# A change to a kernel

A Trainium2 kernel in Tile. Each change is traced through the code before it is run; then its result is given, and at the end why.

## The inputs

From the reference program:

~~~python
kernel_name = 'mk_early_fusion_d2_tok_img256_23ad08'
~~~

The reference program's inputs, by name, type and shape:

~~~text
x: float32 [16, 1, 336, 336]
txt: float32 [16, 128, 256]
L0_tok_conv_w: float32 [4, 1, 2, 2]
L0_tok_conv_b: float32 [4]
L0_tok_wq: float32 [256, 256]
L0_tok_bq: float32 [256]
L0_tok_wk: float32 [256, 256]
L0_tok_bk: float32 [256]
L0_tok_wv: float32 [256, 256]
L0_tok_bv: float32 [256]
L0_tok_wo: float32 [256, 256]
L0_tok_bo: float32 [256]
L0_attn_w_qkv: float32 [768, 256]
L0_attn_b_qkv: float32 [768]
L0_attn_rel_pos: float32 [8, 127]
L0_attn_w_out: float32 [256, 256]
L0_attn_b_out: float32 [256]
L0_ffn_gate_w: float32 [256, 8]
L0_ffn_gate_b: float32 [8]
L0_ffn_W1: float32 [8, 256, 512]
L0_ffn_b1: float32 [8, 512]
L0_ffn_W2: float32 [8, 512, 256]
L0_ffn_b2: float32 [8, 256]
L1_attn_Wk1: float32 [256, 256]
L1_attn_bk1: float32 [256]
L1_attn_Wk2: float32 [256, 64]
L1_attn_bk2: float32 [64]
L1_attn_Wq1: float32 [256, 256]
L1_attn_bq1: float32 [256]
L1_attn_Wq2: float32 [256, 64]
L1_attn_bq2: float32 [64]
L1_attn_Wv: float32 [256, 256]
L1_attn_bv: float32 [256]
L1_attn_ln_w: float32 [256]
L1_attn_ln_b: float32 [256]
L1_attn_Wo: float32 [256, 256]
L1_attn_bo: float32 [256]
L1_ffn_W_ih: float32 [1024, 256]
L1_ffn_W_hh: float32 [1024, 256]
L1_ffn_b_ih: float32 [1024]
L1_ffn_b_hh: float32 [1024]
L1_ffn_W_lin: float32 [2, 256]
L1_ffn_b_lin: float32 [2]
L1_ffn_fw_att: float32 [1, 256]
L1_ffn_bw_att: float32 [1, 256]
~~~

## The kernel

This version passes the check below. Parts that the changes do not touch are left out, as marked.

~~~python
from contextlib import ExitStack
import numpy as np
import concourse.bass as bass
import concourse.tile as tile
from concourse import mybir
from concourse.masks import make_identity
from concourse._compat import with_exitstack
F32 = mybir.dt.float32
AF = mybir.ActivationFunctionType
ALU = mybir.AluOpType
AX = mybir.AxisListType
PSUM = bass.MemoryType.PSUM
D = 256
T = 569
NIMG = 441
NH = 8
E = 8
HID = 512
EPS = 1e-5
PI_BELOW = 3.1415925
ROUND = 12582912.0
NC = 9
COLS = NC * 128
_COL_WIDTHS = [
    ("conv_w", 16), ("conv_b", 4), ("bq", 2), ("bk", 2), ("qb", 2), ("kb", 2),
    ("bk1", 2), ("bq1", 2), ("bk2", 1), ("bq2", 1), ("ln_w", 2), ("ln_b", 2),
    ("freq", 1), ("off", 1), ("isq", NC), ("early", 2),
]
COL = {}
_n = 0
for _name, _w in _COL_WIDTHS:
# ... lines 32 to 39 stand in the diff
REGION = [8 * 128 * len(g) + TILE for g in GROUPS]
TILES = [(2 * 8 * 128 * len(g) + E * (TILE - 1)) // TILE for g in GROUPS]
WPACK = 2 * HID + 4 + 4 * D + D
ROW = {n: i * D for i, n in enumerate(["bv", "bo", "vb", "b_out"])}
NROW = 4 * D
FLOW = {n: i * D for i, n in enumerate(["l1_bv", "l1_bo", "fw", "bw"])}
FLOW["b_lin"] = 4 * D
FLOW["gate_b"] = FLOW["b_lin"] + 2
FLOW["tile_no"] = FLOW["gate_b"] + E
FLOW["region"] = FLOW["tile_no"] + max(TILES)
NFLOW = FLOW["region"] + len(GROUPS) * E
def time_of_rows():
# ... lines 52 to 59 stand in the diff
        tok[at : at + 64] = np.concatenate([544 + np.arange(25), np.full(7, -1), np.arange(32)])
    return seq, tok
UNITS = np.arange(D).reshape(4, 2, 32).transpose(1, 0, 2).reshape(-1)
@with_exitstack
def kernel_body(ctx: ExitStack, tc: tile.TileContext, a: dict, out: bass.AP):
    nc = tc.nc
    NB = out.shape[0]
    NP = NB // 2
    const = ctx.enter_context(tc.tile_pool(name="const", bufs=1))
    ident = const.tile([128, 128], F32, name="ident")
    make_identity(nc, ident)
# ... lines 71 to 73 left out
    nc.scalar.dma_start(flow, a["flow"].to_broadcast([128, NFLOW]))
    mhalf = const.tile([128, NC], F32, name="mhalf")
    nc.vector.memset(mhalf, -0.5)
    def col(name, i=0, lo=0, hi=128):
        return cols[lo:hi, COL[name] + i : COL[name] + i + 1]
    def row(name, n=D, lo=0, hi=128):
        return rows[lo:hi, ROW[name] : ROW[name] + n]
    def frow(name, n=D, at=0):
        return flow[:, FLOW[name] + at : FLOW[name] + at + n]
    first_part = ExitStack()
    hp = first_part.enter_context(tc.tile_pool(name="hp", bufs=1))
    rows = hp.tile([128, NROW], F32, name="rows")
    nc.scalar.dma_start(rows, a["rows"].to_broadcast([128, NROW]))
    H = [hp.tile([128, NC, D], F32, name=f"h{p}") for p in range(NP)]
    for p in range(NP):
        nc.gpsimd.memset(H[p][:, 8, :], 0.0)
# ... lines 90 to 93 left out
    def row_stats(pool, src, n, name, tag="", bufs=2):
        mv = pool.tile([128, n, 2], F32, name=name + "_mv", tag="mv" + tag, bufs=bufs)
        for c in range(n):
            st = pool.tile([128, 6], F32, name=f"{name}_st{c}", tag="st", bufs=4)
            nc.vector.bn_stats(st, src[:, c, :])
            nc.vector.bn_aggr(mv[:, c, :], st)
        rstd = pool.tile([128, n], F32, name=name + "_rstd", tag="rstd" + tag, bufs=bufs)
        nc.gpsimd.tensor_scalar(rstd, mv[:, :, 1], EPS, None, ALU.add)
        nc.gpsimd.tensor_tensor(rstd, rstd, mhalf[:, :n], ALU.pow)
        return mv, rstd
    def norm_rows(pool, src, c, mv, rstd, name, bufs=3, to=None):
        xn = pool.tile([128, D], F32, name=name, tag="xn", bufs=bufs) if to is None else to
        nc.vector.tensor_scalar(
            xn, src[:, c, :], mv[:, c, 0:1], rstd[:, c : c + 1], ALU.subtract, ALU.mult
        )
        return xn
    def normed_columns(pool, psum, p, name, xT_bufs=1, also=None, keep=None):
        xT = pool.tile([128, 2, COLS], F32, name=name + "_xT", tag="xT", bufs=xT_bufs)
        mv, rstd = row_stats(pool, H[p], NC, name)
        for c0 in range(0, NC, 2):
            n = min(2, NC - c0)
            tr = psum.tile([128, 2, 2, 128], F32, name=f"{name}_tr{c0}", tag="tr")
            for j in range(n):
                xn = norm_rows(
                    pool, H[p], c0 + j, mv, rstd, f"{name}_xn{c0 + j}",
# ... lines 119 to 122 left out
                for k in range(2):
                    nc.tensor.transpose(tr[:, j, k, :], xn[:, k * 128 : (k + 1) * 128], ident)
            nc.scalar.copy(
# ... lines 126 to 129 left out
    with ExitStack() as st:
        wp = st.enter_context(tc.tile_pool(name="tok_w", bufs=1))
        wk = st.enter_context(tc.tile_pool(name="tok", bufs=1))
        ps = st.enter_context(tc.tile_pool(name="tok_ps", bufs=2, space=PSUM))
# ... lines 134 to 138 left out
        taps = load_taps(0)
        wq = load_kxn(wp, "tok_wq", 2, D)
        wkk = load_kxn(wp, "tok_wk", 2, D)
        wv = load_kxn(wp, "tok_wv", 2, D)
        wo = load_kxn(wp, "tok_wo", 2, D)
# ... lines 144 to 150 stand in the diff
            nonlocal n_evac
            n_evac += 1
            if n_evac % 2:
                nc.scalar.copy(o, i)
            else:
                nc.vector.tensor_copy(o, i)
        def features(p, s, F):
# ... lines 158 to 160 left out
            for c in range(4):
# ... lines 162 to 170 left out
                pt = ps.tile([128, 4, 128], F32, name=f"ft{b}_{c}", tag="ft", bufs=2)
                for i, (m, k, t0) in enumerate(whole):
                    nc.tensor.transpose(
                        pt[:, i, :112], F[:, s, c, m * 64 : m * 64 + 128], ident[:112, :112]
                    )
                    evac(fT[:, k, t0 : t0 + 110], pt[:, i, :110])
                for i, (m, k, half, t0, n, at) in enumerate(halves):
                    if c % 2 == 0:
                        src = pt[0:64, 0, at : at + n]
                    else:
                        nc.tensor.transpose(
                            pt[0:64, 2 + i, :112], F[:, s, c, m * 64 : m * 64 + 64], ident[:112, :112]
                        )
                        src = pt[0:64, 2 + i, at : at + n]
                    evac(fT[half : half + 64, k, t0 : t0 + n], src)
            return fT
        for p in range(NP):
            F = wk.tile([112, 2, 4, D], F32, name=f"F{p}", tag="F", bufs=1)
            for c in range(4):
                nc.vector.tensor_scalar(
                    F[:, :, c, :], taps[:, :, 0, :], col("conv_w", 4 * c, 0, 112),
                    col("conv_b", c, 0, 112), ALU.mult, ALU.add,
                )
                for i in range(1, 4):
                    nc.vector.scalar_tensor_tensor(
                        F[:, :, c, :], taps[:, :, i, :], col("conv_w", 4 * c + i, 0, 112),
                        F[:, :, c, :], ALU.mult, ALU.add,
# ... lines 198 to 203 stand in the diff
                QT = wk.tile([128, 2, 512], F32, name=f"tQT{b}", tag="QT", bufs=1)
                KT = wk.tile([128, 2, 512], F32, name=f"tKT{b}", tag="KT", bufs=1)
                V = wk.tile([128, 4, D], F32, name=f"tV{b}", tag="V", bufs=1)
                for ec in range(2):
                    for w, dst, bias in ((wq, QT, "bq"), (wkk, KT, "bk")):
                        mm = ps.tile([128, 512], F32, name=f"{bias}mm{b}_{ec}", tag="mm", bufs=3)
                        for k in range(2):
                            nc.tensor.matmul(
                                mm, w[:, k, ec * 128 : (ec + 1) * 128], fT[:, k, :],
                                start=(k == 0), stop=(k == 1),
                            )
                        if dst is QT:
                            nc.vector.tensor_scalar(
                                QT[:, ec, :], mm, col("bq", ec), 1.0 / 16.0, ALU.add, ALU.mult
                            )
                        else:
                            nc.scalar.activation(KT[:, ec, :], mm, AF.Identity, bias=col("bk", ec))
                for c in range(4):
                    mm = ps.tile([128, 512], F32, name=f"vmm{b}_{c}", tag="mm", bufs=3)
                    for k in range(2):
                        nc.tensor.matmul(
                            mm[:, :D], fT[:, k, c * 128 : (c + 1) * 128], wv[:, k, :],
                            start=(k == 0), stop=(k == 1),
                        )
                    nc.vector.tensor_tensor(V[:, c, :], mm[:, :D], row("bv"), ALU.add)
                PT = wk.tile([128, 4, 512], F32, name=f"tPT{b}", tag="PT", bufs=1)
                for c in range(4):
                    sc = ps.tile([128, 512], F32, name=f"tsc{b}_{c}", tag="sc", bufs=2)
                    for ec in range(2):
                        nc.tensor.matmul(
                            sc[:, :NIMG], QT[:, ec, c * 128 : (c + 1) * 128], KT[:, ec, :NIMG],
                            start=(ec == 0), stop=(ec == 1),
                        )
                    nmax = wk.tile([128, 1], F32, name=f"nmax{b}_{c}", tag="nmax", bufs=4)
                    nc.vector.tensor_reduce(nmax, sc[:, :NIMG], AX.X, ALU.max, negate=True)
# ... lines 239 to 241 left out
                    nc.scalar.activation(
                        P[:, :NIMG], sc[:, :NIMG], AF.Exp, bias=nmax, accum_out=ssum
                    )
                    rs = wk.tile([128, 1], F32, name=f"rs{b}_{c}", tag="rs", bufs=4)
                    nc.vector.reciprocal(rs, ssum)
                    nc.vector.tensor_scalar(P[:, :NIMG], P[:, :NIMG], rs, None, ALU.mult)
                    pt = ps.tile([128, 4, 128], F32, name=f"tpt{b}_{c}", tag="pt", bufs=1)
# ... lines 249 to 255 stand in the diff
                        nc.tensor.matmul(
# ... lines 257 to 274 stand in the diff
    HD = [dram.tile([128, NC, D], F32, name=f"HD{p}") for p in range(NP)]
    XS = [dram.tile([E * r + TILE, D], F32, name=f"XS{g}") for g, r in enumerate(REGION)]
    YS = [dram.tile([n * TILE, D], F32, name=f"YS{g}") for g, n in enumerate(TILES)]
    route = tc.alloc_tile_pool(name="route", bufs=1, side="right")
    picked = route.tile([128, NP, 2, NC, E], F32, name="picked")
    share = route.tile([128, NP, 2, NC], F32, name="share")
    slot = route.tile([128, NP, 2, NC], F32, name="slot")
    place0 = route.tile([128, NG, E], F32, name="place0")
    nc.vector.tensor_copy(place0.rearrange("p g e -> p (g e)"), frow("region", NG * E))
    before = route.tile([128, E, E], F32, name="before")
# ... lines 285 to 297 left out
    for g in range(NG):
# ... lines 299 to 301 left out
    def send_rows(p, wk, ps):
        XN = wk.tile([128, NC, D], F32, name=f"XN{p}", tag="XN", bufs=2)
        xT = normed_columns(wk, _Tagged(ps, 2), p, f"b{p}", keep=XN)
        gp = ps.tile([128, NC, E], F32, name=f"gp{p}", tag="rt", bufs=1)
# ... lines 306 to 312 left out
        nc.vector.tensor_tensor(
            pr, gp, frow("gate_b", E).unsqueeze(1).to_broadcast([128, NC, E]), ALU.add
        )
        red = wk.tile([128, NC], F32, name=f"red{p}", tag="red", bufs=1)
        over = red.unsqueeze(2).to_broadcast([128, NC, E])
# ... lines 318 to 324 left out
        own = pr.unsqueeze(3).to_broadcast([128, NC, E, E])
# ... lines 326 to 336 left out
        both = wk.tile([128, NC, E], F32, name=f"both{p}", tag="both", bufs=1)
# ... lines 338 to 341 left out
        for g, cs in enumerate(GROUPS):
# ... lines 343 to 349 left out
        for g, cs in enumerate(GROUPS):
# ... lines 351 to 354 left out
        for of, to in ((pr, share), (place, slot)):
# ... lines 356 to 359 left out
        at = wk.tile([128, 2, NC], mybir.dt.int32, name=f"at{p}", tag="at", bufs=2)
# ... lines 361 to 367 left out
    with ExitStack() as st:
        wp = st.enter_context(tc.tile_pool(name="win_w", bufs=1))
        wk = st.enter_context(tc.tile_pool(name="win", bufs=2))
        ps = st.enter_context(tc.tile_pool(name="win_ps", bufs=1, space=PSUM))
# ... lines 372 to 387 left out
        for p in range(NP):
            xT = normed_columns(wk, _Tagged(ps, 2), p, f"a{p}")
            for third in range(3):
                kb = KB[n_third % 2]
                n_third += 1
                cs = slice(third * 384, third * 384 + 384)
                QT = wk.tile([128, 2, 384], F32, name=f"QT{p}_{third}", tag="QT")
                for ec in range(2):
                    mm = ps.tile([128, 384], F32, name=f"q{p}_{third}_{ec}", tag="mm", bufs=2)
# ... lines 397 to 402 left out
                    mm = ps.tile([128, 384], F32, name=f"k{p}_{third}_{ec}", tag="mm", bufs=2)
# ... lines 404 to 414 left out
                V = wk.tile([128, 3, D], F32, name=f"V{p}_{third}", tag="V")
                for j in range(3):
                    c = 3 * third + j
                    mm = ps.tile([128, 384], F32, name=f"v{p}_{c}", tag="mm", bufs=2)
# ... lines 419 to 424 left out
                for j in range(3):
                    c = 3 * third + j
                    pb = PB[c % 2]
                    sc = ps.tile([128, NH, 64], F32, name=f"sc{p}_{c}", tag="sc", bufs=1)
                    for ec in range(2):
                        for w in range(2):
                            nc.tensor.matmul(
                                sc[64 * w : 64 * w + 64, 4 * ec : 4 * ec + 4, :],
                                QT[:, ec, j * 128 + 64 * w : j * 128 + 64 * w + 64],
                                kb[:, ec, 2 * j + w, :, :],
                                start=True, stop=True,
                            )
                    S = wk.tile([128, NH, 64], F32, name=f"S{p}_{c}", tag="S")
                    nc.vector.scalar_tensor_tensor(
                        S, sc, 32 ** -0.5, relm if c == 8 else rel, ALU.mult, ALU.add
                    )
                    mx = wk.tile([128, NH], F32, name=f"mx{p}_{c}", tag="mx", bufs=3)
                    nc.vector.tensor_reduce(mx, S, AX.X, ALU.max)
                    nc.gpsimd.tensor_tensor(
                        S, S, mx.unsqueeze(2).to_broadcast([128, NH, 64]), ALU.subtract
                    )
                    nc.scalar.activation(S, S, AF.Exp)
                    sm = wk.tile([128, NH], F32, name=f"sm{p}_{c}", tag="sm", bufs=3)
                    nc.vector.tensor_reduce(sm, S, AX.X, ALU.add)
                    rs = wk.tile([128, NH], F32, name=f"rs{p}_{c}", tag="rs", bufs=3)
                    nc.vector.reciprocal(rs, sm)
                    for w in range(2):
                        q = slice(64 * w, 64 * w + 64)
                        (nc.vector if w == 0 else nc.gpsimd).tensor_tensor(
                            pb[q, :, q], S[q], rs[q].unsqueeze(2).to_broadcast([64, NH, 64]), ALU.mult
                        )
                    PT = wk.tile([128, NH, 128], F32, name=f"PT{p}_{c}", tag="PT")
                    for g in range(2):
                        tr = ps.tile([128, 4, 128], F32, name=f"ptr{p}_{c}_{g}", tag="tr", bufs=2)
                        for i in range(4):
                            nc.tensor.transpose(tr[:, i, :], pb[:, 4 * g + i, :], ident)
                        nc.scalar.copy(PT[:, 4 * g : 4 * g + 4, :], tr)
                    av = ps.tile([128, 2, 128], F32, name=f"av{p}_{c}", tag="av", bufs=1)
                    for h in range(NH):
                        r = h % 4
                        nc.tensor.matmul(
                            av[32 * r : 32 * r + 32, h // 4, :], V[:, j, 32 * h : 32 * h + 32],
                            PT[:, h, :], start=True, stop=True,
                        )
                    AT = wk.tile([128, 2, 128], F32, name=f"AT{p}_{c}", tag="AT")
                    nc.vector.tensor_copy(AT, av)
                    ob = ps.tile([128, D], F32, name=f"ob{p}_{c}", tag="ob", bufs=1)
                    for ec in range(2):
                        nc.tensor.matmul(
                            ob, AT[:, ec, :], wout[:, ec, :], start=(ec == 0), stop=(ec == 1)
                        )
                    o = wk.tile([128, D], F32, name=f"o{p}_{c}", tag="o")
# ... lines 477 to 490 stand in the diff
    wl = load_kxn(ls, "W_lin", 2, 2, nc.scalar)
    sums = ls.tile([128, 3, 128], F32, name="sums")
    nc.scalar.dma_start(sums, a["sums"].rearrange("p (i n) -> p i n", i=3))
    rowA = ls.tile([128, D], F32, name="rowA")
    rowB = ls.tile([128, D], F32, name="rowB")
    nc.gpsimd.tensor_tensor(rowA, frow("fw"), frow("bw"), ALU.subtract)
    nc.gpsimd.tensor_scalar(rowA, rowA, 0.5, None, ALU.mult)
    nc.gpsimd.tensor_scalar(rowB, frow("bw"), 0.5, None, ALU.mult)
# ... lines 499 to 507 left out
    for k in range(2):
        for gate in (0, 1, 3):
            v = gate_columns(Whh[:, k, :], gate)
            nc.gpsimd.tensor_scalar(v, v, 0.5, None, ALU.mult)
    bg = ExitStack()
    l1w = bg.enter_context(tc.tile_pool(name="l1w", bufs=1))
    mo = bg.enter_context(tc.tile_pool(name="moe", bufs=2))
    wk = bg.enter_context(tc.tile_pool(name="pha", bufs=1))
    Wih = load_kxn(l1w, "W_ih", 2, 4 * D)
    LB = l1w.tile([128, 4 * D], F32, name="LB")
    with tc.tile_pool(name="lb", bufs=1) as lbp:
        b2 = lbp.tile([128, 4 * D], F32, name="LB2")
        nc.scalar.dma_start(LB, a["lstm_b"][0].to_broadcast([128, 4 * D]))
        nc.scalar.dma_start(b2, a["lstm_b"][1].to_broadcast([128, 4 * D]))
        nc.gpsimd.tensor_tensor(LB, LB, b2, ALU.add)
    for v in (Wih[:, 0, :], Wih[:, 1, :], LB):
        v = gate_columns(v, 2)
        nc.gpsimd.tensor_scalar(v, v, 2.0, None, ALU.mult)
    l1 = {}
    for n in ("Wk1", "Wq1", "Wv", "Wo"):
        l1[n] = load_kxn(l1w, n, 2, D)
    for n in ("Wk2", "Wq2"):
        t = l1w.tile([128, 2, 2, 64], F32, name=n)
        for i in range(2):
            nc.sync.dma_start(t[:, :, i, :], a[n].rearrange("(k p) n -> p k n", p=128))
# ... lines 533 to 539 stand in the diff
    def experts(g):
        NT, most = TILES[g], E * REGION[g]
        count = mo.tile([128, E], F32, name=f"count{g}", tag="count", bufs=1)
        nc.vector.tensor_tensor(
            count, place0[:, g, :], frow("region", E, g * E), ALU.subtract
        )
        need = mo.tile([128, E], F32, name=f"need{g}", tag="need", bufs=1)
        nc.vector.tensor_scalar(need, count, 1.0 / TILE, 0.5 - 0.5 / TILE, ALU.mult, ALU.add)
# ... lines 548 to 556 left out
        nc.vector.tensor_tensor(
            past, frow("tile_no", NT).unsqueeze(2).to_broadcast([128, NT, E]),
            end[:, 1:].unsqueeze(1).to_broadcast([128, NT, E]), ALU.is_ge,
# ... lines 560 to 562 left out
        nc.vector.tensor_tensor(
            past, past, need.unsqueeze(1).to_broadcast([128, NT, E]), ALU.mult
# ... lines 565 to 568 left out
        nc.vector.tensor_scalar(first, first, float(TILE), None, ALU.mult)
        nc.vector.scalar_tensor_tensor(
            first, expert, float(REGION[g]), first, ALU.mult, ALU.add
# ... lines 572 to 577 left out
        nc.vector.scalar_tensor_tensor(
            shift, end[:, :E], float(TILE), frow("region", E, g * E), ALU.mult, ALU.subtract
        )
        for c in GROUPS[g]:
            part = mo.tile([128, NP, 2, E], F32, name=f"ypart{c}", tag="ypart", bufs=1)
# ... lines 583 to 594 left out
        for e in range(E):
            at = planned(2 * NT + e, most - TILE)
            fill(g, nc.sync.dma_start(
                XS[g][bass.ds(at, TILE), :].rearrange("(i p) d -> p i d", p=128), zeros
            ))
        for j in range(NT):
            at = planned(j, most)
            e = planned(NT + j, E - 1)
            xs = mo.tile([128, 2, D], F32, name=f"xs{g}_{j}", tag="xs")
            nc.sync.dma_start(xs, XS[g][bass.ds(at, TILE), :].rearrange("(i p) d -> p i d", p=128))
            w = mo.tile([128, WPACK], F32, name=f"w{g}_{j}", tag="w")
            nc.sync.dma_start(w, a["wpack"][bass.ds(e, 1)].rearrange("e p n -> (e p) n"))
# ... lines 607 to 610 left out
            tr = bank(f"xtr{g}_{j}", "mo", 2).rearrange("p (k n) -> p k n", k=2)
            for k in range(2):
                for i in range(2):
                    nc.tensor.transpose(
                        tr[:, k, 128 * i : 128 * i + 128], xs[:, i, 128 * k : 128 * k + 128], ident
# ... lines 616 to 619 left out
            for half in range(2):
                hp = bank(f"hp{g}_{j}_{half}", "mo", 2).rearrange("p (i n) -> p i n", i=2)
                for i in range(2):
                    hc = 2 * half + i
# ... lines 624 to 628 left out
                for i in range(2):
                    hc = 2 * half + i
                    nc.scalar.activation(hT[:, hc, :], hp[:, i, :], AF.Gelu, bias=b1[:, hc : hc + 1])
            y = bank(f"y{g}_{j}", "mo", 2).rearrange("p (i n) -> p i n", i=2)
# ... lines 633 to 635 left out
                        y[:, i, :], hT[:, hc, 128 * i : 128 * i + 128], w2[:, hc, :],
                        start=(hc == 0), stop=(hc == 3),
                    )
            ys = mo.tile([128, 2, D], F32, name=f"ys{g}_{j}", tag="ys")
            nc.vector.tensor_tensor(ys, y, b2.unsqueeze(1).to_broadcast([128, 2, D]), ALU.add)
# ... lines 641 to 647 stand in the diff
            st = wk.tile([128, 6], F32, name=f"{name}_st{c}", tag="st", bufs=2)
            nc.vector.bn_stats(st, src[:, c, :])
# ... lines 650 to 657 stand in the diff
        nc.gpsimd.tensor_tensor(rstd[:, :n], rstd[:, :n], mhalf[:, :n], ALU.pow)
        if scale is not None:
            nc.gpsimd.tensor_scalar(rstd[:, :n], rstd[:, :n], scale, None, ALU.mult)
        return mv, rstd
    def norm(src, n, mv, rstd, name):
        xn = wk.tile([128, 2, D], F32, name=name, tag=name[0] + "xn")
        for c in range(n):
            nc.vector.tensor_scalar(
                xn[:, c, :], src[:, c, :], mv[:, c, 0:1], rstd[:, c : c + 1],
                ALU.subtract, ALU.mult,
            )
        return xn
    def turn(xn, n, name):
        tr = bank(name).rearrange("p (k n) -> p k n", k=2)
        for c in range(n):
            for k in range(2):
                nc.tensor.transpose(
# ... lines 675 to 686 stand in the diff
                    out=y, out_offset=None, in_=YS[[g for g in range(NG) if c in GROUPS[g]][0]],
                    in_offset=bass.IndirectOffsetOnAxis(ap=yat[:, p, i, c : c + 1], axis=0),
                )
                nc.vector.scalar_tensor_tensor(
                    h[:, j, :], y, share[:, p, i, c : c + 1], h[:, j, :], ALU.mult, ALU.add
                )
        mv, rstd = stats(h, n, f"f{u}")
        xn = norm(h, n, mv, rstd, f"fxn{u}")
        hb = wk.tile([128, 2, D], F32, name=f"fhb{u}", tag="hb")
        nc.gpsimd.tensor_tensor(hb[:, :n], h[:, :n], xn[:, :n], ALU.add)
# ... lines 697 to 703 stand in the diff
        nc.scalar.copy(xT[:, :, :N], turn(xn, n, f"ftr{u}"))
        g = {}
        for name in ("k", "q"):
            e = bank(f"e{name}{u}").rearrange("p (k n) -> p k n", k=2)
            g[name] = wk.tile([128, 2, 256], F32, name=f"g{name}{u}", tag="g", bufs=2)
# ... lines 709 to 714 left out
            for oc in range(2):
                nc.scalar.activation(
                    g[name][:, oc, :N], e[:, oc, :N], AF.Gelu, bias=col(f"b{name}1", oc)
                )
        v = bank(f"v{u}").rearrange("p (k n) -> p k n", k=2)
# ... lines 720 to 725 left out
        nc.vector.tensor_tensor(
            V[:, at : at + n, :], v[:, :n, :],
            frow("l1_bv").unsqueeze(1).to_broadcast([128, n, D]), ALU.add,
        )
        z = bank(f"z{u}").rearrange("p (k n) -> p k n", k=2)
        y = wk.tile([128, 2, 256], F32, name=f"fy{u}", tag="fy")
        for i, name in enumerate(("k", "q")):
# ... lines 733 to 737 left out
        for i, name in enumerate(("k", "q")):
            nc.scalar.activation(y[:, i, :N], z[:, i, :N], AF.Tanh, bias=col(f"b{name}2"))
        y = y[:, :, :N]
        nc.vector.tensor_scalar(y, y, col("freq"), col("off"), ALU.mult, ALU.add)
        w = wk.tile([128, 2, 256], F32, name=f"fw{u}", tag="fw")[:, :, :N]
# ... lines 743 to 786 stand in the diff
        nT = wk.tile([128, 2, 256], F32, name=f"nT{u}", tag="nT")
        for k in range(2):
            nc.vector.tensor_scalar(
                nT[:, k, :N], tr[:, k, :], col("ln_w", k), col("ln_b", k), ALU.mult, ALU.add
            )
        po = bank(f"po{u}").rearrange("p (k n) -> p k n", k=2)
        for j in range(n):
            for k in range(2):
                nc.tensor.matmul(
                    po[:, j, :], nT[:, k, j * 128 : (j + 1) * 128], l1["Wo"][:, k, :],
# ... lines 797 to 812 stand in the diff
        nc.scalar.copy(xT[:, :, :N], turn(xn, n, f"dtr{u}"))
        xps = {}
        for j in range(n):
            xps[j] = wk.tile([128, 4 * D], F32, name=f"xps{u}_{j}", tag="xps")
            for half in range(2):
                at_n = slice(512 * half, 512 * half + 512)
                mm = bank(f"xm{u}_{j}_{half}")
                for k in range(2):
                    nc.tensor.matmul(
                        mm, xT[:, k, j * 128 : (j + 1) * 128], Wih[:, k, at_n],
# ... lines 823 to 861 stand in the diff
    nc.vector.memset(run["act"][:, 192:], 0.0)
    tail = {}
    def steps(j, u, n):
        xp = XP[run["unit"] % 2]
        for q in range(4):
            nc.sync.dma_start(xp[32 * q : 32 * q + NB, :n, :], XPD[j][q, :, u : u + n, :])
        X = ls.tile([128, 2, STEPS, NB], F32, name=f"X{run['unit']}", tag="X", bufs=4)
        gates = {}
        def begin(t):
            gates[t] = ps.tile([128, 512], F32, name=f"g{j}_{u}_{t}", tag="g", bufs=2)
            nc.tensor.matmul(
                gates[t][:, :D], ident, xp[:, t, :], start=True, stop=(j, u, t) == (0, 0, 0)
            )
        with tc.manual_schedule(engines=order):
            begin(0)
            for t in range(n):
                g = gates.pop(t)
                at = f"{j}_{u}_{t}"
                if run["before"] is not None:
                    for k in range(2):
                        for q in range(4):
                            nc.tensor.matmul(
                                g[32 * q : 32 * q + NB, :D], run["before"][:, k, :],
# ... lines 885 to 889 left out
                nc.scalar.activation(act[:, :192], g[:, :192], AF.Tanh, scale=0.5)
                to = ls.tile([128, 64], F32, name=f"to{at}", tag="to", bufs=3)
                nc.scalar.activation(to, g[:, 192:D], AF.Tanh, scale=0.5)
                ab = ls.tile([128, 2, 64], F32, name=f"ab{at}", tag="ab", bufs=2)
                nc.vector.scalar_tensor_tensor(
                    ab, act[:, :128].rearrange("p (g x) -> p g x", g=2), 1.0,
                    act[:, 128:].rearrange("p (g x) -> p g x", g=2), ALU.add, ALU.mult,
                )
                act = ls.tile([128, 4 * 64], F32, name=f"act{at}", tag="act", bufs=3)
                nc.vector.scalar_tensor_tensor(
                    act[:, 192:], ab[:, 1, :], 0.5, ab[:, 0, :], ALU.mult, ALU.add
                )
                cT = ls.tile([128, 2, 32], F32, name=f"cT{at}", tag="cT", bufs=2)
                nc.vector.transpose(cT.rearrange("p k x -> p (k x)"), act[:, 192:])
                toT = ls.tile([128, 2, 32], F32, name=f"toT{at}", tag="toT", bufs=2)
                nc.vector.transpose(toT.rearrange("p k x -> p (k x)"), to)
                th = ls.tile([128, 2, NB], F32, name=f"th{at}", tag="th", bufs=2)
# ... lines 907 to 913 left out
    def sums_of(j, u, n, X):
        unit, m = run["unit"] - 1, NB * n
        same, earlier = sums[:, 0, :], sums[:, 1, :]
        hf = ls.tile([128, D], F32, name=f"hf{unit}", tag="hf", bufs=3)
        nc.sync.dma_start(
            hf[:m], HF[j][u : u + n].rearrange("t b d -> (t b) d")
        )
        acc = ps.tile([128, 512], F32, name=f"fin{unit}", tag="fin", bufs=1)
# ... lines 922 to 925 left out
        nc.vector.scalar_tensor_tensor(
            lg[:m], acc[:m, D : D + 2], 0.5, frow("b_lin", 2)[:m], ALU.mult, ALU.add
# ... lines 928 to 930 left out
        for k in range(2):
            nc.tensor.matmul(
                acc[:m, :D].rearrange("p (q k x) -> p k q x", k=2, q=4)[:, k], xk[k], ident,
# ... lines 934 to 936 left out
        nc.vector.tensor_scalar(w[:m], acc[:m, :D], gate[:m], None, ALU.mult)
        wa = ls.tile([128, D], F32, name=f"wa{unit}", tag="wa", bufs=2)
        nc.gpsimd.tensor_tensor(wa[:m], w[:m], rowA[:m], ALU.mult)
        nc.gpsimd.tensor_tensor(w[:m], w[:m], rowB[:m], ALU.mult)
# ... lines 941 to 954 left out
        nc.vector.tensor_tensor(o[:m], acc[:m, D:], hf[:m], ALU.add)
        if "O" not in tail:
            nc.sync.dma_start(PD[unit], o)
    def lstm(j):
        for u, n in UNITS_OF[j]:
# ... lines 960 to 985 stand in the diff
    nc.tensor.matmul(total[:, :D], one, tail["w"][:NB], start=False, stop=True)
    T1 = op.tile([128, D], F32, name="T1")
    nc.scalar.copy(T1, total[:, :D])
    last = ps.tile([128, 512], F32, name="last", tag="fin", bufs=1)
    nc.tensor.matmul(last[:NB, :D], same[:, :NB], WB, start=True, stop=False)
    nc.tensor.matmul(last[:NB, :D], ident[:NB, :NB], tail["w"][:NB], start=False, stop=True)
    O, full = tail["O"], T // STEPS
    nc.vector.tensor_tensor(O[:NB, full, :], O[:NB, full, :], last[:NB, :D], ALU.add)
    nc.sync.dma_start(out[:, full * STEPS, :], O[:NB, full, :])
    for i, u0 in enumerate(range(0, full, 12)):
        u1 = min(u0 + 12, full)
        cut = u0 + 2 * (u1 - u0) // 3
        for eng, lo, hi in ((nc.vector, u0, cut), (nc.gpsimd, cut, u1)):
            eng.tensor_tensor(
                O[:, lo:hi, :], O[:, lo:hi, :],
                T1.unsqueeze(1).to_broadcast([128, hi - lo, D]), ALU.add,
            )
        for b in range(NB):
            (nc.sync, nc.scalar)[b % 2].dma_start(
                out[b, u0 * STEPS : u1 * STEPS, :].rearrange("(u t) d -> t u d", t=STEPS),
                O[b::NB, u0:u1, :],
# ... lines 1007 to 1009 left out
        self.pool, self.bufs = pool, bufs
    def tile(self, shape, dtype, **kw):
        return self.pool.tile(shape, dtype, bufs=self.bufs, **kw)
def layouts(i):
    f = {k: np.asarray(v) for k, v in i.items()}
# ... lines 1015 to 1017 left out
    pad = np.zeros((nb, 4, 112 * D), np.float32)
    pad[:, :, :28224] = taps
    a["taps"] = pad.reshape(nb, 4, 112, D).transpose(0, 2, 1, 3)
    a["txt"] = f["txt"]
    for n in ("wq", "wk", "wv", "wo"):
# ... lines 1023 to 1025 left out
    at = np.arange(64)[:, None] - np.arange(64)[None, :] + 63
    a["rel"] = f["L0_attn_rel_pos"][:, at].transpose(1, 0, 2)
# ... lines 1028 to 1041 left out
    a["lstm_b"] = np.stack([gates(f["L1_ffn_" + n])[:, 0] for n in ("b_ih", "b_hh")])[:, None, :]
    a["W_lin"] = f["L1_ffn_W_lin"].T[UNITS]
    seq, tok = time_of_rows()
    cols = np.zeros((128, NCOL), np.float32)
# ... lines 1046 to 1049 left out
    def every(v):
        return np.repeat(v.reshape(1, -1), 128, 0)
# ... lines 1052 to 1059 left out
    for n in ("bk2", "bq2"):
        put(n, split(np.concatenate([f["L1_attn_" + n]] * 2)))
    half = np.arange(128) % 64 // 16
    put("freq", (2.0 ** half)[:, None])
    put("off", np.where(np.arange(128) < 64, 0.5, 0.0)[:, None])
    put("isq", split(1.0 / np.sqrt(64.0 * (np.maximum(tok, 0) + 1))))
    half = np.arange(128) % 64
    put("early", np.stack([(seq[1024:] == at) & (half >= 32) for at in range(2)], 1))
    a["cols"] = cols
    a["rows"] = np.concatenate(
        [f["L0_tok_bv"], f["L0_tok_bo"], f["L0_attn_b_qkv"][2 * D :], f["L0_attn_b_out"]]
    )[None, :]
    a["flow"] = np.concatenate(
        [f["L1_attn_bv"], f["L1_attn_bo"], f["L1_ffn_fw_att"].reshape(-1),
         f["L1_ffn_bw_att"].reshape(-1), f["L1_ffn_b_lin"], f["L0_ffn_gate_b"],
         np.arange(max(TILES), dtype=np.float32)]
        + [r * np.arange(E, dtype=np.float32) for r in REGION]
    )[None, :]
    group = np.concatenate([np.zeros(25), np.ones(7), np.full(32, 2)])
    apart = np.where(group[:, None] == group[None, :], 0.0, -1e30)
    a["wmask"] = np.concatenate([apart, apart]).astype(np.float32)
# ... lines 1081 to 1087 stand in the diff
    one = np.arange(128)[:, None] == rb[None, :]
    a["sums"] = np.concatenate([same, same & (rt[:, None] < rt[None, :]), one], 1).astype(
        np.float32
    )
    return {k: np.ascontiguousarray(v) for k, v in a.items()}
def kernel(**inputs):
    import concourse.bacc as _bacc
    from concourse.bass_utils import run_bass_kernel_spmd as _run
    arrays = {f"in_{n}": v for n, v in layouts(inputs).items()}
    nb = inputs["x"].shape[0]
    nc = _bacc.Bacc("TRN2", target_bir_lowering=False, num_devices=1)
    args = {
        n[3:]: nc.dram_tensor(n, v.shape, mybir.dt.from_np(v.dtype), kind="ExternalInput").ap()
        for n, v in arrays.items()
# ... lines 1102 to 1107 left out
~~~

## The check

Each version is built for the chip and then run in the instruction-level simulator with its race detector on. The run must end, and the outputs must be finite and agree with the reference within bounds. A version can fail by a data race, a semaphore race, a deadlock, NaN or inf, wrong values, a read of memory that it has not written, or a refusal by the build. The simulator fills memory that was never written with NaN and refuses most reads of bytes that still belong to an earlier tile. Tile gives a tile its slot at its first write; tiles of one tag take their slots in the order in which the code first writes them, while other ready work may be reordered; a deadlock over slots is found when the kernel is built.

## Change 1, to the kernel above

~~~diff
--- before.py
+++ after.py
@@ -32,8 +32,8 @@
     COL[_name] = _n
     _n += _w
 NCOL = _n
-GROUPS = [[8], [0, 4], [1, 5], [2, 6], [3, 7]]
-BLOCKS = [(0, 32)] + [(32 + 128 * i, 128) for i in range(4)] + [(544, 25)]
+GROUPS = [[8, 0, 1, 2, 3, 4, 5, 6, 7]]
+BLOCKS = [(0, 32)] + [(32 + 64 * i, 64) for i in range(8)] + [(544, 25)]
 STEPS = 8
 UNITS_OF = [[(u, min(STEPS, n - u)) for u in range(0, n, STEPS)] for _, n in BLOCKS]
 TILE = 256
@@ -52,8 +52,8 @@
     seq = np.zeros(COLS, np.int64)
     tok = np.zeros(COLS, np.int64)
     for c in range(8):
-        seq[c * 128 : (c + 1) * 128] = c // 4
-        tok[c * 128 : (c + 1) * 128] = 32 + 128 * (c % 4) + np.arange(128)
+        seq[c * 128 : (c + 1) * 128] = np.arange(128) // 64
+        tok[c * 128 : (c + 1) * 128] = 32 + 64 * c + np.arange(128) % 64
     for s in range(2):
         at = 1024 + 64 * s
         seq[at : at + 64] = s
@@ -144,7 +144,8 @@
         for p in range(NP):
             for s in range(2):
                 txt = a["txt"][2 * p + s]
-                nc.sync.dma_start(H[p][25:128, 4 * s + 3, :], txt[0:103, :])
+                nc.sync.dma_start(H[p][64 * s + 25 : 64 * s + 64, 6, :], txt[0:39, :])
+                nc.sync.dma_start(H[p][64 * s : 64 * s + 64, 7, :], txt[39:103, :])
                 nc.sync.dma_start(H[p][64 * s : 64 * s + 25, 8, :], txt[103:128, :])
         n_evac = 0
         def evac(o, i):
@@ -198,6 +199,7 @@
                     )
             if p + 1 < NP:
                 taps = load_taps(p + 1)
+            AT = {}
             for s in range(2):
                 b = 2 * p + s
                 fT = features(p, s, F)
@@ -249,7 +251,7 @@
                     for t in range(4):
                         nc.tensor.transpose(pt[:, t, :], P[:, t * 128 : (t + 1) * 128], ident)
                     nc.scalar.copy(PT[:, :, c * 128 : (c + 1) * 128], pt)
-                AT = wk.tile([128, 2, 512], F32, name=f"tAT{b}", tag="AT", bufs=1)
+                AT[s] = wk.tile([128, 2, 512], F32, name=f"tAT{b}", tag="AT", bufs=3)
                 for ec in range(2):
                     mm = ps.tile([128, 512], F32, name=f"avmm{b}_{ec}", tag="mm", bufs=3)
                     for t in range(4):
@@ -257,18 +259,20 @@
                             mm, V[:, t, ec * 128 : (ec + 1) * 128], PT[:, t, :],
                             start=(t == 0), stop=(t == 3),
                         )
-                    nc.scalar.copy(AT[:, ec, :], mm)
-                for c, r0, t0, n in [(4 * s + j, 0, 32 + 128 * j, 128) for j in range(3)] + [
-                    (4 * s + 3, 0, 416, 25), (8, 64 * s + 32, 0, 32)
-                ]:
-                    mm = ps.tile([128, 512], F32, name=f"omm{b}_{c}", tag="mm", bufs=3)
-                    for ec in range(2):
+                    nc.scalar.copy(AT[s][:, ec, :], mm)
+            for c, r0, t0, n in [(c, 0, 32 + 64 * c, 64) for c in range(6)] + [
+                (6, 0, 416, 25), (8, 32, 0, 32)
+            ]:
+                mm = ps.tile([128, 512], F32, name=f"omm{p}_{c}", tag="mm", bufs=3)
+                for ec in range(2):
+                    for s in range(2):
                         nc.tensor.matmul(
-                            mm[r0 : r0 + n, :D], AT[:, ec, t0 : t0 + n], wo[:, ec, :],
-                            start=(ec == 0), stop=(ec == 1),
-                        )
+                            mm[64 * s + r0 : 64 * s + r0 + n, :D], AT[s][:, ec, t0 : t0 + n],
+                            wo[:, ec, :], start=(ec == 0), stop=(ec == 1),
+                        )
+                for lo, hi in [(0, 128)] if n == 64 else [(r0, r0 + n), (64 + r0, 64 + r0 + n)]:
                     nc.vector.tensor_tensor(
-                        H[p][r0 : r0 + n, c, :], mm[r0 : r0 + n, :D], row("bo", D, r0, r0 + n), ALU.add
+                        H[p][lo:hi, c, :], mm[lo:hi, :D], row("bo", D, lo, hi), ALU.add
                     )
     NG = len(GROUPS)
     dram = ctx.enter_context(tc.tile_pool(name="dram", bufs=1, space=bass.MemoryType.DRAM))
@@ -477,14 +481,16 @@
                     nc.vector.tensor_tensor(o, ob, row("b_out"), ALU.add)
                     nc.gpsimd.tensor_tensor(H[p][:, c, :], H[p][:, c, :], o, ALU.add)
             nc.sync.dma_start(HD[p], H[p])
-            send_rows(p, wk, ps)
+            if p:
+                send_rows(p - 1, wk, ps)
+        send_rows(NP - 1, wk, ps)
     first_part.close()
     HB = [dram.tile([128, NC, D], F32, name=f"HB{p}") for p in range(NP)]
     HF = [dram.tile([n, NB, D], F32, name=f"HF{j}") for j, (_, n) in enumerate(BLOCKS)]
     XPD = [dram.tile([4, NB, n, D], F32, name=f"XPD{j}") for j, (_, n) in enumerate(BLOCKS)]
-    PHD = [dram.tile([128, 2, 128], F32, name=f"PHD{p}") for p in range(NP)]
-    VD = [dram.tile([128, D], F32, name=f"VD{p}") for p in range(NP)]
-    PD = [dram.tile([128, D], F32, name=f"PD{u}") for u in range(sum(map(len, UNITS_OF[:4])))]
+    PHD = dram.tile([128, 2, NP * 128], F32, name="PHD")
+    VD = dram.tile([128, NP, D], F32, name="VD")
+    PD = [dram.tile([128, D], F32, name=f"PD{u}") for u in range(sum(map(len, UNITS_OF[:-2])))]
     ls = ctx.enter_context(tc.tile_pool(name="lstm", bufs=1))
     ps = ctx.enter_context(tc.tile_pool(name="flow_ps", bufs=1, space=PSUM))
     Whh = load_kxn(ls, "W_hh", 2, 4 * D, nc.scalar)
@@ -533,7 +539,7 @@
         l1[n] = t
     masks = l1w.tile([128, 2, 128], F32, name="masks")
     nc.sync.dma_start(masks, a["masks"].rearrange("p (i n) -> p i n", i=2))
-    S = [l1w.tile([128, D], F32, name=f"S{b}") for b in range(NB)]
+    S = [l1w.tile([128, 2, 2, D], F32, name=f"S{p}") for p in range(0, NP, 2)]
     yat = l1w.tile([128, NP, 2, NC], mybir.dt.int32, name="yat")
     def bank(name, tag="mm", bufs=3):
         return ps.tile([128, 512], F32, name=name, tag=tag, bufs=bufs)
@@ -641,7 +647,6 @@
             nc.sync.dma_start(
                 YS[g][j * TILE : (j + 1) * TILE, :].rearrange("(i p) d -> p i d", p=128), ys
             )
-            yield
     def stats(src, n, name, scale=None):
         mv = wk.tile([128, 2, 2], F32, name=name + "_mv", tag="mv", bufs=2)
         for c in range(n):
@@ -650,8 +655,7 @@
             nc.vector.bn_aggr(mv[:, c, :], st)
         rstd = wk.tile([128, 2], F32, name=name + "_rstd", tag="rstd", bufs=2)
         if scale is not None:
-            nc.gpsimd.tensor_scalar(rstd[:, :n], mv[:, :n, 1], scale, None, ALU.mult)
-            nc.gpsimd.tensor_scalar(rstd[:, :n], rstd[:, :n], scale, None, ALU.mult)
+            nc.gpsimd.tensor_scalar(rstd[:, :n], mv[:, :n, 1], scale, scale, ALU.mult, ALU.mult)
             nc.gpsimd.tensor_scalar(rstd[:, :n], rstd[:, :n], EPS, None, ALU.add)
         else:
             nc.gpsimd.tensor_scalar(rstd[:, :n], mv[:, :n, 1], EPS, None, ALU.add)
@@ -675,12 +679,12 @@
                     tr[:, k, c * 128 : (c + 1) * 128], xn[:, c, k * 128 : (k + 1) * 128], ident
                 )
         return tr[:, :, : n * 128]
-    def front(p, cs, PHI, V, at):
-        n, u = len(cs), f"{p}_{cs[0]}"
+    def front(items, PHI, V, at):
+        n, u = len(items), "{}_{}".format(*items[0])
         h = wk.tile([128, 2, D], F32, name=f"fh{u}", tag="h", bufs=2)
-        for j, c in enumerate(cs):
+        for j, (p, c) in enumerate(items):
             nc.sync.dma_start(h[:, j, :], HD[p][:, c, :])
-        for j, c in enumerate(cs):
+        for j, (p, c) in enumerate(items):
             for i in range(2):
                 y = wk.tile([128, D], F32, name=f"yg{u}_{j}_{i}", tag="yg", bufs=4)
                 nc.gpsimd.indirect_dma_start(
@@ -697,7 +701,7 @@
         nc.gpsimd.tensor_tensor(
             hb[:, :n], hb[:, :n], frow("l1_bo").unsqueeze(1).to_broadcast([128, n, D]), ALU.add
         )
-        for j, c in enumerate(cs):
+        for j, (p, c) in enumerate(items):
             nc.sync.dma_start(HB[p][:, c, :], hb[:, j, :])
         N = n * 128
         xT = wk.tile([128, 2, 256], F32, name=f"fxT{u}", tag="xT")
@@ -743,44 +747,47 @@
         nc.vector.tensor_scalar(w, y, 0.5, ROUND, ALU.mult, ALU.add)
         nc.vector.tensor_scalar(w, w, ROUND, -2.0, ALU.subtract, ALU.mult)
         nc.gpsimd.tensor_tensor(PHI[:, :, at * 128 : at * 128 + N], y, w, ALU.add)
-    def back(p, cs, PHI, V, at, late=False):
-        n, u = len(cs), f"{p}_{cs[0]}_{late}"
+    def back(items, PHI, V, at, late=False):
+        n, u = len(items), "{}_{}_{}".format(*items[0], late)
+        c8 = items[0][1] == 8
         r = bank(f"r{u}").rearrange("p (k n) -> p k n", k=2)
-        for j, c in enumerate(cs):
+        sc = bank(f"sc{u}").rearrange("p (j i n) -> p j i n", j=2, i=2)
+        for j in range(n):
             key = PHI[:, 0, (at + j) * 128 : (at + j + 1) * 128]
+            nc.tensor.matmul(
+                sc[:, j, 0, :], key, PHI[:, 1, (at + j) * 128 : (at + j + 1) * 128],
+                start=True, stop=True,
+            )
+            if not late:
+                nc.tensor.transpose(sc[:, j, 1, :], key, ident)
+        w = wk.tile([128, 2, 128], F32, name=f"w{u}", tag="w")
+        mask = masks[:, 1 if c8 else 0, :].unsqueeze(1).to_broadcast([128, n, 128])
+        nc.vector.tensor_tensor(w[:, :n], sc[:, :n, 0, :], mask, ALU.mult)
+        if not late:
+            kT = wk.tile([128, 2, 128], F32, name=f"kT{u}", tag="kT")
+            nc.scalar.copy(kT[:, :n], sc[:, :n, 1, :])
+        for j, (p, c) in enumerate(items):
             query = PHI[:, 1, (at + j) * 128 : (at + j + 1) * 128]
-            sc = bank(f"sc{u}_{j}")
-            nc.tensor.matmul(sc[:, :128], key, query, start=True, stop=True)
-            w = wk.tile([128, 128], F32, name=f"w{u}_{j}", tag="w", bufs=2)
-            nc.vector.tensor_tensor(w, sc[:, :128], masks[:, 1 if c == 8 else 0, :], ALU.mult)
-            if c < 8:
-                reads = [(r[:, j, :], query, S[2 * p + c // 4])]
-            elif late:
-                reads = [
-                    (r[64 * s : 64 * s + 64, j, :], query[:, 64 * s : 64 * s + 64], S[2 * p + s])
-                    for s in range(2)
-                ]
+            reads = not c8 or late
+            nc.tensor.matmul(r[:, j, :], w[:, j, :], V[:, at + j, :], start=True, stop=not reads)
+            for s in range(2 if reads else 0):
+                half = slice(64 * s, 64 * s + 64)
+                nc.tensor.matmul(r[half, j, :], query[:, half], S[p // 2][:, s, j, :], start=False, stop=True)
+        for s in range(2 if not late else 0):
+            half = slice(64 * s, 64 * s + 64)
+            ds = bank(f"ds{u}_{s}").rearrange("p (k n) -> p k n", k=2)
+            if c8:
+                own = wk.tile([128, 2, D], F32, name=f"own{u}_{s}", tag="own")
+                nc.gpsimd.tensor_scalar(own, V[:, at : at + 2, :], col("early", s), None, ALU.mult)
+            for j in range(n):
+                lhs, rhs = (kT[:, j, :], own[:, j, :]) if c8 else (kT[half, j, :], V[half, at + j, :])
+                nc.tensor.matmul(ds[:, j, :], lhs, rhs, start=True, stop=True)
+            state = S[items[0][0] // 2][:, s]
+            if c8:
+                nc.scalar.copy(state, ds)
             else:
-                reads = []
-            nc.tensor.matmul(r[:, j, :], w, V[:, at + j, :], start=True, stop=not reads)
-            for o, q, state in reads:
-                nc.tensor.matmul(o, q, state, start=False, stop=True)
-            if not late:
-                nc.tensor.transpose(sc[:, 128:256], key, ident)
-                kT = wk.tile([128, 128], F32, name=f"kT{u}_{j}", tag="kT", bufs=2)
-                nc.scalar.copy(kT, sc[:, 128:256])
-                ds = bank(f"ds{u}_{j}").rearrange("p (k n) -> p k n", k=2)
-                if c < 8:
-                    nc.tensor.matmul(ds[:, 0, :], kT, V[:, at + j, :], start=True, stop=True)
-                    state = S[2 * p + c // 4]
-                    nc.vector.tensor_tensor(state, state, ds[:, 0, :], ALU.add)
-                else:
-                    for s in range(2):
-                        own = wk.tile([128, D], F32, name=f"own{u}_{s}", tag="own", bufs=2)
-                        nc.gpsimd.tensor_scalar(own, V[:, at, :], col("early", s), None, ALU.mult)
-                        nc.tensor.matmul(ds[:, s, :], kT, own, start=True, stop=True)
-                        nc.scalar.copy(S[2 * p + s], ds[:, s, :])
-        mv, rstd = stats(r, n, f"r{u}", col("isq", cs[0]))
+                nc.vector.tensor_tensor(state, state, ds, ALU.add)
+        mv, rstd = stats(r, n, f"r{u}", col("isq", items[0][1]))
         xn = norm(r, n, mv, rstd, f"rxn{u}")
         tr = turn(xn, n, f"rtr{u}")
         N = n * 128
@@ -797,16 +804,15 @@
                     start=(k == 0), stop=(k == 1),
                 )
         h = wk.tile([128, 2, D], F32, name=f"bh{u}", tag="bh")
-        for j, c in enumerate(cs):
+        for j, (p, c) in enumerate(items):
             nc.sync.dma_start(h[:, j, :], HB[p][:, c, :])
         nc.vector.tensor_tensor(h[:, :n], po[:, :n, :], h[:, :n], ALU.add)
-        if cs[0] < 8:
-            goes = [(1 + cs[0], 2 * p + s, s, 0, 128) for s in range(2)]
-        else:
-            goes = [(5 if late else 0, 2 * p + s, 0, 64 * s + (0 if late else 32), 25 if late else 32)
-                    for s in range(2)]
-        for block, b, j, r0, m in goes:
-            nc.sync.dma_start(HF[block][:, b, :], h[r0 : r0 + m, j, :])
+        block, r0, m = (len(BLOCKS) - 1, 0, 25) if late else (0, 32, 32) if c8 else (1 + items[0][1], 0, 64)
+        for j, (p, c) in enumerate(items):
+            for s in range(2):
+                nc.sync.dma_start(
+                    HF[block][:, 2 * p + s, :], h[64 * s + r0 : 64 * s + r0 + m, j, :]
+                )
         mv, rstd = stats(h, n, f"d{u}")
         xn = norm(h, n, mv, rstd, f"dxn{u}")
         xT = wk.tile([128, 2, 256], F32, name=f"dxT{u}", tag="dxT")
@@ -823,39 +829,36 @@
                         start=(k == 0), stop=(k == 1),
                     )
                 nc.vector.tensor_tensor(xps[j][:, at_n], mm, LB[:, at_n], ALU.add)
-            for block, b, i, r0, m in goes:
-                if i == j:
+            p = items[j][0]
+            in_rows = xps[j].rearrange("t (q d) -> t q d", q=4)
+            if m == 64:
+                nc.sync.dma_start(
+                    XPD[block][:, 2 * p : 2 * p + 2].rearrange("q s t d -> (s t) q d"), in_rows
+                )
+            else:
+                for s in range(2):
                     nc.sync.dma_start(
-                        XPD[block][:, b].rearrange("q t d -> t q d"),
-                        xps[j][r0 : r0 + m, :].rearrange("t (q d) -> t q d", q=4),
+                        XPD[block][:, 2 * p + s].rearrange("q t d -> t q d"),
+                        in_rows[64 * s + r0 : 64 * s + r0 + m],
                     )
     def phasors(i):
-        cs = [8] if i == 8 else [i, 4 + i]
-        n = len(cs)
-        per = 8 // n
-        for p0 in range(0, NP, per):
-            PHI = wk.tile([128, 2, 8 * 128], F32, name=f"PHI{i}_{p0}", tag="PHI")
-            V = wk.tile([128, 8, D], F32, name=f"V{i}_{p0}", tag="V")
-            for p in range(p0, p0 + per):
-                front(p, cs, PHI, V, n * (p - p0))
-                yield
-            nc.scalar.activation(PHI, PHI, AF.Sin, scale=PI_BELOW)
-            for p in range(p0, p0 + per):
-                at = n * (p - p0)
-                if i == 8:
-                    nc.sync.dma_start(PHD[p], PHI[:, :, at * 128 : (at + 1) * 128])
-                    nc.sync.dma_start(VD[p], V[:, at, :])
-                back(p, cs, PHI, V, at)
-                yield
+        PHI = wk.tile([128, 2, NP * 128], F32, name=f"PHI{i}", tag="PHI")
+        V = wk.tile([128, NP, D], F32, name=f"V{i}", tag="V")
+        for p in range(0, NP, 2):
+            front([(p, i), (p + 1, i)], PHI, V, p)
+        nc.scalar.activation(PHI, PHI, AF.Sin, scale=PI_BELOW)
+        if i == 8:
+            nc.sync.dma_start(PHD, PHI)
+            nc.sync.dma_start(VD, V)
+        for p in range(0, NP, 2):
+            back([(p, i), (p + 1, i)], PHI, V, p)
     def last_tokens():
-        PHI = wk.tile([128, 2, 8 * 128], F32, name="PHI_late", tag="PHI")
-        V = wk.tile([128, 8, D], F32, name="V_late", tag="V")
-        for p in range(NP):
-            nc.sync.dma_start(PHI[:, :, p * 128 : (p + 1) * 128], PHD[p])
-            nc.sync.dma_start(V[:, p, :], VD[p])
-        for p in range(NP):
-            back(p, [8], PHI, V, p, late=True)
-            yield
+        PHI = wk.tile([128, 2, NP * 128], F32, name="PHI_late", tag="PHI")
+        V = wk.tile([128, NP, D], F32, name="V_late", tag="V")
+        nc.sync.dma_start(PHI, PHD)
+        nc.sync.dma_start(V, VD)
+        for p in range(0, NP, 2):
+            back([(p, 8), (p + 1, 8)], PHI, V, p, late=True)
     order = {mybir.EngineType.PE, mybir.EngineType.DVE, mybir.EngineType.Activation}
     run = {"unit": 0, "act": None, "before": None}
     run["act"] = ls.tile([128, 4 * 64], F32, name="act_init", tag="act", bufs=3)
@@ -960,26 +963,23 @@
             with tc.high_priority():
                 X = steps(j, u, n)
             sums_of(j, u, n, X)
-    def finish(work):
-        for _ in work:
-            pass
-    finish(experts(0))
-    finish(phasors(8))
+    for g in range(NG):
+        experts(g)
+    phasors(8)
     lstm(0)
-    for i in range(4):
-        finish(experts(i + 1))
-        finish(phasors(i))
-        if i < 3:
+    for i in range(8):
+        phasors(i)
+        if i < 7:
             lstm(i + 1)
-    finish(last_tokens())
+    last_tokens()
     bg.close()
     route.release()
     op = ctx.enter_context(tc.tile_pool(name="out", bufs=1))
     tail["O"] = op.tile([128, sum(map(len, UNITS_OF)), D], F32, name="O")
     for u in range(len(PD)):
         nc.sync.dma_start(tail["O"][:, u, :], PD[u])
-    lstm(4)
-    lstm(5)
+    lstm(8)
+    lstm(9)
     same, one = sums[:, 0, :], sums[:NB, 2, :]
     total = ps.tile([128, 512], F32, name="total", tag="fin", bufs=1)
     nc.tensor.matmul(total[:, :D], same, WB, start=True, stop=False)
@@ -1081,7 +1081,8 @@
     a["strict"] = (np.arange(128)[:, None] < np.arange(128)[None, :]).astype(np.float32)
     ks, kt, kh = seq[1024:, None], tok[1024:, None], half[:, None] >= 32
     seen = (ks == ks.T) & (kh == kh.T) & (kt >= 0) & (kt <= kt.T)
-    tri = np.arange(128)[:, None] <= np.arange(128)[None, :]
+    own = np.arange(128) // 64
+    tri = (np.arange(128)[:, None] <= np.arange(128)[None, :]) & (own[:, None] == own[None, :])
     a["masks"] = np.concatenate([tri, seen], 1).astype(np.float32)
     rt, rb = np.divmod(np.arange(128), nb)
     same = rb[:, None] == rb[None, :]
~~~

### Trace

1. Hunks in diff order.
- GROUPS becomes one group of 9 chunks; BLOCKS becomes 32, 8×64, 25. Touches REGION, TILES, NFLOW, XS, YS, UNITS_OF.
- time_of_rows: chunk c holds sequence 0 in rows 0–63 and sequence 1 in rows 64–127, tokens 32+64c onward.
- txt DMAs go to chunks 6, 7, 8 of H[p].
- `AT` becomes a dict; tag "AT" goes from bufs 1 to 3.
- Output projection: both sequences share one "mm" tile.
- `send_rows` is delayed by one p.
- PHD and VD become single DRAM tiles; PD uses `UNITS_OF[:-2]`.
- S becomes four tiles [128,2,2,D].
- `yield` is dropped; two multiplies in `stats` are fused.
- `front` and `back` take (p, c) items; the tiles `sc`, `w`, `kT` and `own` are reshaped and `ds` is re-indexed.
- HF and XPD stores are re-indexed.
- phasors, last_tokens and the driver loop are rewritten.
- The `tri` mask is limited to one sequence.

2. Sizes. `rt, rb = divmod(arange(128), nb)` with STEPS=8 gives NB=16, NP=8. REGION=[8·128·9+256]=9472. TILES=(18432+8·255)//256=79. XS holds 8·9472+256 rows in DRAM. "AT" grows by 2×4 KiB; the token phase total cannot be formed. S stays 16 KiB (4×4 KiB against 16×1 KiB). "own" is 2 KiB, as 2×1 KiB was. The plan tile of `experts` grows with NT=79; its lines are left out.

3. H coverage. Chunk 6 holds tokens 416–479: 416–440 are image tokens (rows 0–24, item `(6, 0, 416, 25)`), and `txt[0:39]` fills rows 25–63. Chunk 7 holds tokens 480–543, which is `txt[39:103]`. `txt[103:128]` is 544–568 in chunk 8. Items c=0..5 read AT columns 32–95 up to 352–415. Chunk 8 takes columns 0–31 into rows 32–63 and 96–127; rows 25–31 keep the memset. Every row of H has a writer. Do the 64-token windows move? They start at 32+64k as before, so their contents are unchanged.

4. Projection PSUM: do two interleaved groups in one bank clear each other? The Trainium skill, "PSUM — Partial Sum Buffer", says a first matmul clears bits only for the bank's quadrants that it writes. For n=64, s=0 writes quadrants 0–1 and s=1 writes 2–3. For n=25 the quadrants are 0 and 2; for chunk 8 they are 1 and 3. The groups are disjoint. The adds read only rows just written: (0,128), or (0,25) and (64,89), or (32,64) and (96,128). AT[0] and AT[1] are live together, within 3 slots.

5. Delayed `send_rows`. It reads H[p-1], final after its windows, and H stays alive until `first_part.close()`. Each p is sent exactly once: 0–6 in the loop, 7 after it. Its "tr" and "xT" tiles are written and consumed inside the call, so no slot is held across a wait on a later tile.

6. LSTM counts. Units: 4+64+4=72. `UNITS_OF[:-2]` covers blocks 0–7, 4+56=60 units; the old `[:4]` gave 4+48=52. lstm(0) to lstm(7) run before `tail["O"]` exists and fill PD[0..59]. lstm(8) and lstm(9) add 8+4 units. `full`=569//8=71 is within 72. lstm(i+1) follows phasors(i), which writes HF[1+i] and XPD[1+i].

7. Slots of tag "mm" (3) in `back`. Code order of first writes: sc (A), r (B), ds0 (C), ds1. ds1 needs A free; sc is read only by the w multiply and the kT copy, which depend on nothing later. `tr` can then take C, released by the state update. `po` follows once ds1 or r is released by `norm`. "own" has one slot: own1 waits for the ds0 matmuls, which precede it. No cycle forms. sc is [128,2,2,128], exactly 2 KiB; all its writes have `start=True` with nothing accumulated afterwards.

8. Accumulation into r. For j=0 the `start=True` matmul covers 128 partitions, columns 0–255; the two half matmuls add on quadrants 0–1 and 2–3. The j=1 start clears the bank's bits after j=0 has finished, and data stay. Matmuls complete in program order, per the same page. The operands `query[:, half]` [128,64] and `S[p//2][:, s, j, :]` [128,256] both start at partition 0. Items start at even p, so j equals p%2 and the index matches `state = S[..][:, s]`, shaped [128,2,D] like ds. Tile orders the r reads of S before the update. The first write to S is the c8 copy in phasors(8), before any read.

9. The ds matmuls for c<8. `kT[half, j, :]` and `V[half, at+j, :]` have K=64, starting at partition 0 for s=0 and 64 for s=1: two row tiles. The Trainium skill, "TensorE: Matmul & The Clock Gate", requires the row position to match the operands' start partition, and both operands agree. Could the two row tiles hit one bank? ds0 and ds1 are separate tiles; while both are live they are in separate banks. Both j writes within one ds use the same row tile. With r in B, ds1 cannot take C before the VectorE add has read ds0. Later 128-row writes into those banks also wait for the evacuating read.

10. Values. `tri` removes cross-sequence pairs, and rows within a half ascend in token order. `col("isq", c)` is per row and both items share c. The fused `tensor_scalar(.., scale, scale, mult, mult)` has two fp32 SBUF pointer scalars and equals the old pair. For c8, `early` masks V for both items by partition, which suits the layout shared by every p. The late pass adds the full state to the rows of each half, as before.

11. Stores. HF[1+c][:, 2p+s] takes 64 rows from 64s; block 0 takes rows 32–63 of each half, block 9 rows 0–24. `XPD[block][:, 2p:2p+2].rearrange("q s t d -> (s t) q d")` merges s and t. XPD is [4,16,64,256]: the s stride is 64·256 and the t stride is 256 over 64 counts, so the merge is uniform, 128 rows by 4 runs of 1 KiB. For m=32 and m=25 the per-s branch runs. PHD [128,2,1024] and VD [128,8,256] match PHI and V, and are written in phasors(8) before last_tokens reads them.

12. `experts` and `planned`. With the `yield` gone, `experts(g)` runs at the call. It now makes 2·79+8 `planned` calls in one go; the total before was TILES 15 and 4×23. The body of `planned` and the grouped routing loops of `send_rows` are left out. Since all of YS is one group, it is complete in code order before the first gather in `front`.

13. Weighing. No printed line gives a race, an unwritten read, a slot cycle or a wrong index. The riskiest new access is the pair of half-K matmuls into ds, closed by `ds = bank(f"ds{u}_{s}")`, which gives each row tile its own PSUM tile. The remaining risk is space in the token phase and the unseen routing lines with a group of nine. The forecast is a pass.

Verdict before the run: it passes the check (chance of passing: 69 in 100).

### Result

The version passed the check. It also gave the right result on a Trainium2 chip.

## Why change 1 passed

A near version failed with a data race:

~~~text
PsumBankConflict: PSUM bank conflict (core 0): PE WRITE(ds0_0_False_0_15380) and the earlier PE WRITE(ds0_0_False_0_15380) both use PSUM bank 2, partitions 0-31, and nothing orders them: the earlier instruction is PE instruction #5443 and engine PE is only synchronized with PE instructions through #5437. PSUM collision: two Tensor Engine matmuls from different row tiles (stationary operands at SBUF partitions 0 and 64, tiling mode 64x128) write the same PSUM bank quadrant (partitions 0-127 and 0-127) without ordering. The PE array runs different row tiles of one tiling mode concurrently; on trn2 this is NRT error 1004 (PSUM_COLLISION) at 4 or more fp32 columns per matmul and silently wrong s [cut]
~~~

From that version to this one:

~~~diff
--- before.py
+++ after.py
@@ -540,5 +540,5 @@
     masks = l1w.tile([128, 2, 128], F32, name="masks")
     nc.sync.dma_start(masks, a["masks"].rearrange("p (i n) -> p i n", i=2))
-    S = [l1w.tile([128, 2, D], F32, name=f"S{p}") for p in range(NP)]
+    S = [l1w.tile([128, 2, 2, D], F32, name=f"S{p}") for p in range(0, NP, 2)]
     yat = l1w.tile([128, NP, 2, NC], mybir.dt.int32, name="yat")
     def bank(name, tag="mm", bufs=3):
@@ -773,21 +773,19 @@
             for s in range(2 if reads else 0):
                 half = slice(64 * s, 64 * s + 64)
-                nc.tensor.matmul(r[half, j, :], query[:, half], S[p][:, s, :], start=False, stop=True)
-        for j, (p, c) in enumerate(items if not late else []):
-            ds = bank(f"ds{u}_{j}").rearrange("p (k n) -> p k n", k=2)
-            for s in range(2):
-                if c8:
-                    own = wk.tile([128, D], F32, name=f"own{u}_{j}_{s}", tag="own")
-                    nc.gpsimd.tensor_scalar(own, V[:, at + j, :], col("early", s), None, ALU.mult)
-                    nc.tensor.matmul(ds[:, s, :], kT[:, j, :], own, start=True, stop=True)
-                else:
-                    half = slice(64 * s, 64 * s + 64)
-                    nc.tensor.matmul(
-                        ds[:, s, :], kT[half, j, :], V[half, at + j, :], start=True, stop=True
-                    )
+                nc.tensor.matmul(r[half, j, :], query[:, half], S[p // 2][:, s, j, :], start=False, stop=True)
+        for s in range(2 if not late else 0):
+            half = slice(64 * s, 64 * s + 64)
+            ds = bank(f"ds{u}_{s}").rearrange("p (k n) -> p k n", k=2)
             if c8:
-                nc.scalar.copy(S[p], ds)
+                own = wk.tile([128, 2, D], F32, name=f"own{u}_{s}", tag="own")
+                nc.gpsimd.tensor_scalar(own, V[:, at : at + 2, :], col("early", s), None, ALU.mult)
+            for j in range(n):
+                lhs, rhs = (kT[:, j, :], own[:, j, :]) if c8 else (kT[half, j, :], V[half, at + j, :])
+                nc.tensor.matmul(ds[:, j, :], lhs, rhs, start=True, stop=True)
+            state = S[items[0][0] // 2][:, s]
+            if c8:
+                nc.scalar.copy(state, ds)
             else:
-                nc.vector.tensor_tensor(S[p], S[p], ds, ALU.add)
+                nc.vector.tensor_tensor(state, state, ds, ALU.add)
         mv, rstd = stats(r, n, f"r{u}", col("isq", items[0][1]))
         xn = norm(r, n, mv, rstd, f"rxn{u}")
~~~

The weakest place is the state update in `back` for c<8, where `kT[half, j, :]` and `V[half, at + j, :]` contract over 64 partitions starting at 0 for s=0 and at 64 for s=1: two row tiles. The rule comes from the Trainium skill, "PSUM — Partial Sum Buffer", and the message agrees: different row tiles may not write one bank at the same time, and program order on TensorE does not separate them. The line that keeps it right is `ds = bank(f"ds{u}_{s}")` inside the loop over s: each row tile has its own PSUM tile, and the two writes `ds[:, j, :]` into one tile share a row tile. `S` is reshaped to [128, 2, 2, D] so that `S[items[0][0] // 2][:, s]` matches that tile.

The near version took `ds = bank(f"ds{u}_{j}")` and wrote `ds[:, s, :]` for both s into it. The message names this pair: two PE writes to `ds0_0_False_0_15380` in bank 2, stationary operands at partitions 0 and 64. The name gives p=0, c=0, j=0, the first item with c<8. The c8 items run earlier and use all 128 partitions of `kT[:, j, :]`, so they did not collide. Disjoint columns of one bank give no protection.

The trace in hindsight. Step 9 decided it: it saw the two row tiles and closed the risk on one PSUM tile per s, the line the near version lacked. The pass settles the doubts left in steps 2, 12 and 13: space in the token phase, and `planned` and the routing of `send_rows` with a group of nine chunks and 79 tiles. Steps 2, 5, 6 and 12 rested in part on left-out lines: the plan tile, the body of `send_rows`, the increment of `run["unit"]` behind the index into `PD`, and `planned`.

To carry over. When a change packs two sequences into the partition halves of a tile and multiplies each half on its own, check the start partition of each matmul's stationary operand and that matmuls from different row tiles write different PSUM tiles; separate columns of one bank are not enough.
